# A change to a kernel

A Trainium2 kernel in Tile. Each change is traced through the code before it is run; then its result is given, and at the end why.

## The inputs

From the reference program:

~~~python
kernel_name = 'mk_sandwich_d1_jaxref_r4_ddaa05'
_drawn_inputs = setup_inputs
def setup_inputs(seed: int=0):
    np.random.seed(seed)
    _w = jnp.asarray
    def _L0_attn_setup():
        import jax, jax.numpy as jnp
        import numpy as np
        import math
        D_MODEL = 512
        N_HEADS = 16
        D_HEAD = 128
        BATCH = 2
        SEQ = 512
        key = jax.random.key(seed)
        ks = jax.random.split(key, 5)
        std = 0.02
        x = jax.random.normal(ks[0], (BATCH, SEQ, D_MODEL), dtype=jnp.float32)
        W_Q = std * jax.random.normal(ks[1], (N_HEADS, D_HEAD, D_MODEL), dtype=jnp.float32)
        W_K = std * jax.random.normal(ks[2], (N_HEADS, D_HEAD, D_MODEL), dtype=jnp.float32)
        W_V = std * jax.random.normal(ks[3], (N_HEADS, D_HEAD, D_MODEL), dtype=jnp.float32)
        W_O = std * jax.random.normal(ks[4], (N_HEADS, D_MODEL, D_HEAD), dtype=jnp.float32)
        return {'x': x, 'W_Q': W_Q, 'W_K': W_K, 'W_V': W_V, 'W_O': W_O}
    _L0_attn_in = _L0_attn_setup()
    def _L0_ffn_setup():
        import jax, jax.numpy as jnp
        import numpy as np
        D_MODEL = 512
        HIDDEN = int(2 * D_MODEL * 4 / 3)
        def ternary_quant(w):
            s = jnp.mean(jnp.abs(w))
            q = jnp.clip(jnp.round(w / s), -1.0, 1.0) * s
            return w + jax.lax.stop_gradient(q - w)
        key = jax.random.key(seed)
        k0, k1, k2, k3 = jax.random.split(key, 4)
        x = jax.random.normal(k0, (4, 1024, D_MODEL), dtype=jnp.float32)
        std_in = 1.0 / np.sqrt(D_MODEL)
        std_h = 1.0 / np.sqrt(HIDDEN)
        w1 = jax.random.uniform(k1, (HIDDEN, D_MODEL), jnp.float32, -std_in, std_in)
        w3 = jax.random.uniform(k2, (HIDDEN, D_MODEL), jnp.float32, -std_in, std_in)
        w2 = jax.random.uniform(k3, (D_MODEL, HIDDEN), jnp.float32, -std_h, std_h)
        return {'x': x, 'w1': w1, 'w3': w3, 'w2': w2}
    _L0_ffn_in = _L0_ffn_setup()
    _d = {'L0_attn_x': _L0_attn_in['x'], 'L0_attn_W_Q': _L0_attn_in['W_Q'], 'L0_attn_W_K': _L0_attn_in['W_K'], 'L0_attn_W_V': _L0_attn_in['W_V'], 'L0_attn_W_O': _L0_attn_in['W_O'], 'L0_ffn_w1': _L0_ffn_in['w1'], 'L0_ffn_w3': _L0_ffn_in['w3'], 'L0_ffn_w2': _L0_ffn_in['w2']}
    _x0 = _d['L0_attn_x']
    _d['L0_attn_x'] = jax.random.normal(jax.random.fold_in(jax.random.key(seed), 1), (2, 1024, 512), dtype=_x0.dtype)
    del _x0
    return _d
def setup_inputs(seed=0):
    import zlib
    import numpy as np
    out = dict(_drawn_inputs(seed))
    spreads = {}
    factors = {}
    for name, (base, spread) in spreads.items():
        noise = np.random.default_rng([zlib.crc32(name.encode()), seed]).standard_normal(out[name].shape)
        drawn = base * np.exp(spread * noise) if base else spread * noise
        out[name] = jnp.asarray(drawn.astype(out[name].dtype))
    for name, factor in factors.items():
        out[name] = (out[name] * factor).astype(out[name].dtype)
    return out
~~~

## The kernel

This version passes the check below.

~~~python
from contextlib import ExitStack
import concourse.bass as bass
import concourse.tile as tile
from concourse import mybir
from concourse.bass import ds, ts
from concourse.masks import make_identity
from concourse._compat import with_exitstack
FP = mybir.dt.float32
FR = mybir.dt.float32r
U16 = mybir.dt.uint16
AF = mybir.ActivationFunctionType
ALU = mybir.AluOpType
AX = mybir.AxisListType
PSUM = bass.MemoryType.PSUM
P = 128
EPS = 1e-5
MASKED = -1.0e9
KEPT = 3.0e38
@with_exitstack
def sandwich_kernel(
    ctx: ExitStack,
    tc: tile.TileContext,
    x: bass.AP,
    wq: bass.AP,
    wk: bass.AP,
    wv: bass.AP,
    wo: bass.AP,
    w1: bass.AP,
    w3: bass.AP,
    w2: bass.AP,
    out: bass.AP,
):
    nc = tc.nc
    B, S, D = x.shape
    NP = wq.shape[0]
    F = w1.shape[1]
    NC = D // P
    NT = S // P
    QB = 512
    QT = QB // P
    TB = 512
    NF = (F + P - 1) // P
    FL = F - (NF - 1) * P
    FC = 455
    NS = F // FC
    assert NS * FC == F and B == 2 and S == 2 * TB and NC == 4
    SCALE = 1.0 / float(P) ** 0.5
    const = ctx.enter_context(tc.tile_pool(name="const", bufs=1))
    ident = const.tile([P, P], FP, name="ident")
    make_identity(nc, ident)
    causal = const.tile([P, P], FP, name="causal")
    nc.gpsimd.memset(causal, KEPT)
    nc.gpsimd.affine_select(
        out=causal, in_=causal, compare_op=ALU.is_ge, fill=MASKED,
        base=0, pattern=[[-1, P]], channel_multiplier=1,
    )
    ones = const.tile([P, P], FP, name="ones")
    nc.gpsimd.memset(ones, 1.0)
    eps = const.tile([P, 1], FP, name="eps")
    nc.gpsimd.memset(eps, EPS)
    keep = ctx.enter_context(tc.tile_pool(name="keep", bufs=1))
    acc = keep.tile([P, NT, D], FP, name="acc")
    scales = [keep.tile([P, 3], FP, name=f"scales{k}") for k in range(3)]
    mv_in = [keep.tile([P, NT, 2], FP, name=f"mv_in{b}") for b in range(B)]
    mv_mid = [keep.tile([P, NT, 2], FP, name=f"mv_mid{b}") for b in range(B)]
    r_mid = [keep.tile([P, NT], FP, name=f"r_mid{b}") for b in range(B)]
    small = ctx.enter_context(tc.tile_pool(name="small", bufs=4))
    xblocks = ctx.enter_context(tc.tile_pool(name="xblocks", bufs=8))
    dram = ctx.enter_context(
        tc.tile_pool(name="dram", bufs=1, space=bass.MemoryType.DRAM)
    )
    mid0 = dram.tile([S, D], FP, name="mid0")
    def row_stats(mv, src):
        st = small.tile([P, nc.vector.BN_STATS_DIM], FP, name="bnst")
        nc.vector.bn_stats(out=st, in_=src)
        nc.vector.bn_aggr(out=mv, in_=st)
    def reciprocal_std(mv, n, r=None):
        if r is None:
            r = small.tile([P, n], FP, name="rstd", tag=f"rstd{n}")
        nc.scalar.activation(r, mv[:, :, 1], AF.Sqrt, bias=eps)
        nc.vector.reciprocal(r, r)
        return r
    def normalise(dst, src, mv, r, t):
        nc.vector.tensor_scalar(
            dst, src, mv[:, t, 0:1], r[:, t : t + 1], ALU.subtract, ALU.mult
        )
    def pieces(k):
        if k < 2:
            w = (w1, w3)[k]
            return [
                (w[ts(c, P), ts(j, FC)], P, FC) for c in range(NC) for j in range(NS)
            ]
        return [
            (w2[ds(c * P, P if c < NF - 1 else FL), :], P if c < NF - 1 else FL, D)
            for c in range(NF)
        ]
    def mean_abs_units(k, pool, psum_pool):
        todo = pieces(k)
        part = keep.tile([P, len(todo)], FP, name=f"part{k}")
        def one(n):
            src, rows, cols = todo[n]
            if n == 0:
                nc.gpsimd.memset(part, 0.0)
            raw = pool.tile([P, D], FP, name="xt")
            nc.sync.dma_start(raw[:rows, :cols], src)
            nc.vector.tensor_reduce(
                part[:rows, n : n + 1], raw[:rows, :cols], axis=AX.X, op=ALU.add,
                apply_absolute_value=True,
            )
        def last():
            tot = small.tile([P, 1], FP, name="wtot")
            nc.vector.tensor_reduce(tot, part, axis=AX.X, op=ALU.add)
            ps = psum_pool.tile([P, 512], FP, name="tr")
            nc.tensor.matmul(ps[:, 0:1], lhsT=ones, rhs=tot, start=True, stop=True)
            for i, f in enumerate((0.5, -0.5, 1.0)):
                nc.vector.tensor_scalar(
                    scales[k][:, i : i + 1], ps[:, 0:1], 1.0 / (D * F), f,
                    ALU.mult, ALU.mult,
                )
        return [lambda n=n: one(n) for n in range(len(todo))] + [last]
    def ternary(dst, w, sc, tmp):
        nc.gpsimd.tensor_scalar(tmp, w, sc[:, 1:2], None, ALU.is_lt)
        nc.vector.scalar_tensor_tensor(dst, w, sc[:, 0:1], tmp, ALU.is_gt, ALU.subtract)
    split = {}
    def split_unit(b, tb, t, stage, psum_pool, tag):
        if t == 0:
            split[b, tb] = [xblocks.tile([P, 2, TB], FR, name="xb") for _ in range(4)]
        bl = split[b, tb]
        tt = tb * QT + t
        xt = stage.tile([P, D], FP, name="xt")
        if b == 0:
            nc.sync.dma_start(xt, mid0[ts(tt, P), :])
            src = xt
        else:
            src = acc[:, tt, :]
        normalise(xt, src, mv_mid[b], r_mid[b], tt)
        ps = psum_pool.tile([P, NC, P], FP, name="trx", tag=tag)
        for c in range(NC):
            nc.tensor.transpose(ps[:, c, :], xt[:, ts(c, P)], ident)
        for h in range(2):
            hi, lo = bl[h][:, :, ts(t, P)], bl[2 + h][:, :, ts(t, P)]
            nc.scalar.copy(hi, ps[:, 2 * h : 2 * h + 2, :])
            nc.vector.tensor_tensor(lo, ps[:, 2 * h : 2 * h + 2, :], hi, ALU.subtract)
    with ExitStack() as att:
        ppool = att.enter_context(tc.tile_pool(name="p", bufs=2))
        wpool = att.enter_context(tc.tile_pool(name="w", bufs=6))
        cpool = att.enter_context(tc.tile_pool(name="c", bufs=2))
        qkpool = att.enter_context(tc.tile_pool(name="qk", bufs=2))
        vpool = att.enter_context(tc.tile_pool(name="v", bufs=2))
        hpool = att.enter_context(tc.tile_pool(name="half", bufs=2))
        htpool = att.enter_context(tc.tile_pool(name="halfT", bufs=4))
        ptpool = att.enter_context(tc.tile_pool(name="pt", bufs=2))
        zpool = att.enter_context(tc.tile_pool(name="z", bufs=2))
        tpool = att.enter_context(tc.tile_pool(name="t", bufs=3))
        xpool = att.enter_context(tc.tile_pool(name="x", bufs=3))
        ps_s = att.enter_context(tc.tile_pool(name="ps_s", bufs=2, space=PSUM))
        ps_t = att.enter_context(tc.tile_pool(name="ps_t", bufs=1, space=PSUM))
        ps_m = att.enter_context(tc.tile_pool(name="ps_m", bufs=3, space=PSUM))
        xs, blocks, r_in = {}, {}, {}
        def stats_unit(b, t):
            if b == 0:
                xt = acc[:, t, :]
            else:
                xt = xpool.tile([P, D], FP, name="xt")
            nc.sync.dma_start(xt, x[b, ts(t, P), :])
            row_stats(mv_in[b][:, t, :], xt)
        def std_unit(b, t0, n):
            if b not in r_in:
                r_in[b] = keep.tile([P, NT], FP, name=f"r_in{b}")
            reciprocal_std(mv_in[b][:, t0 : t0 + n, :], n, r_in[b][:, t0 : t0 + n])
        def block_unit(b, t):
            k, tl = divmod(t, QT)
            if tl == 0:
                blocks[b, k] = [xblocks.tile([P, 2, TB], FP, name="xb") for _ in range(2)]
            if b == 0:
                src = xt = acc[:, t, :]
            else:
                src = xt = xpool.tile([P, D], FP, name="xt")
                nc.sync.dma_start(xt, x[b, ts(t, P), :])
            normalise(xt, src, mv_in[b], r_in[b], t)
            ps = ps_t.tile([P, NC, P], FP, name="tr")
            for c in range(NC):
                nc.tensor.transpose(ps[:, c, :], xt[:, ts(c, P)], ident)
            for j in range(2):
                dst = blocks[b, k][j][:, :, ts(tl, P)]
                if b == 0 and j == 1:
                    nc.vector.tensor_copy(dst, ps[:, 2 * j : 2 * j + 2, :])
                else:
                    nc.scalar.copy(dst, ps[:, 2 * j : 2 * j + 2, :])
        def sums_unit(b):
            eng = nc.vector if b == 0 else nc.gpsimd
            (b11, b21), (b12, b22) = blocks[b, 0], blocks[b, 1]
            t1, t2, t3, t4 = (xblocks.tile([P, 2, TB], FP, name="xb") for _ in range(4))
            eng.tensor_tensor(t1, b12, b11, ALU.subtract)
            eng.tensor_tensor(t2, b22, t1, ALU.subtract)
            eng.tensor_tensor(t3, b22, b12, ALU.subtract)
            eng.tensor_tensor(t4, b21, t2, ALU.subtract)
            xs[b] = [b11, b21, b22, t4, t1, t2, t3]
        weights = {}
        def load_weight(kind, pr):
            w = wpool.tile([P, NC, 2 * P], FP, name="w_sb")
            if kind == 3:
                nc.sync.dma_start(w, wo[pr].rearrange("p h (c d) -> p (h c) d", c=2))
                weights[kind, pr] = w.rearrange("p (h c) d -> p h (c d)", h=2)
                return
            nc.sync.dma_start(w, (wq, wk, wv)[kind][pr])
            a11, a12 = w[:, 0:2, 0:P], w[:, 2:4, 0:P]
            a21, a22 = w[:, 0:2, P : 2 * P], w[:, 2:4, P : 2 * P]
            sums = cpool.tile([P, 4, 2, P], FP, name="sums")
            s1, s2, s3, s4 = (sums[:, k] for k in range(4))
            nc.gpsimd.tensor_tensor(s1, a21, a22, ALU.add)
            nc.gpsimd.tensor_tensor(s2, s1, a11, ALU.subtract)
            nc.gpsimd.tensor_tensor(s3, a11, a21, ALU.subtract)
            nc.gpsimd.tensor_tensor(s4, a12, s2, ALU.subtract)
            weights[kind, pr] = [a11, a12, s4, a22, s1, s2, s3]
        proj = {}
        def project_units(g, kind):
            b, pr = divmod(g, NP)
            held = {}
            def product(n, ps, start):
                a, bb = weights[kind, pr][n - 1], xs[b][n - 1]
                for c in range(2):
                    if kind < 2:
                        nc.tensor.matmul(
                            ps, lhsT=a[:, c, :], rhs=bb[:, c, :],
                            start=start and c == 0, stop=True, skip_group_check=True,
                        )
                        continue
                    for t in range(QT):
                        nc.tensor.matmul(
                            ps[:, ts(t, P)], lhsT=bb[:, c, ts(t, P)], rhs=a[:, c, :],
                            start=start and c == 0 and t == 0, stop=True,
                            skip_group_check=True,
                        )
            scale = SCALE if kind == 0 else 1.0
            def part(i, k):
                if kind < 2:
                    return proj[g, kind][:, i, ts(k, TB)]
                return proj[g, kind][:, ts(k, QT), ts(i, P)]
            def shaped(ps):
                return ps if kind < 2 else ps.rearrange("p (t e) -> p t e", t=QT)
            def copy(dst, ps):
                if kind == 0:
                    nc.scalar.mul(dst, ps, SCALE)
                else:
                    nc.scalar.copy(dst, ps)
            def keep_copy(name, ps):
                held[name] = tpool.tile([P, TB], FP, name="held")
                copy(held[name], ps)
            def plus(dst, ps, name):
                other = shaped(held[name])
                if kind == 0:
                    nc.vector.scalar_tensor_tensor(
                        dst, shaped(ps), SCALE, other, ALU.mult, ALU.add
                    )
                else:
                    nc.vector.tensor_tensor(dst, shaped(ps), other, ALU.add)
            def u1():
                if kind < 2:
                    proj[g, kind] = qkpool.tile([P, 2, S], FP, name=("q", "k")[kind])
                else:
                    proj[g, kind] = vpool.tile([P, NT, 2 * P], FP, name="v_sb")
                held["x"] = ps_m.tile([P, TB], FP, name="mm")
                product(1, held["x"], True)
                keep_copy("p1", held["x"])
            def u2():
                held["y"] = ps_m.tile([P, TB], FP, name="mm")
                product(2, held["y"], True)
                plus(part(0, 0), held["y"], "p1")
            def u3():
                product(6, held["x"], False)
                keep_copy("u2", held["x"])
            def u4():
                product(5, held["y"], True)
                keep_copy("p5", held["y"])
            def u5():
                product(7, held["x"], False)
                plus(part(1, 1), held["x"], "p5")
            def u6():
                product(3, held["y"], False)
                plus(part(0, 1), held["y"], "u2")
            def u7():
                product(4, held["x"], False)
                copy(part(1, 0), shaped(held["x"]))
            return [u1, u2, u3, u4, u5, u6, u7]
        zs = {}
        def output_units(g):
            b, pr = divmod(g, NP)
            def unit(t):
                ps = ps_m.tile([P, TB], FP, name="mm")
                for j in range(2):
                    nc.tensor.matmul(
                        ps, lhsT=zs[g][:, j, ts(t, P)], rhs=weights[3, pr][:, j, :],
                        start=(j == 0), stop=(j == 1),
                    )
                if pr == 0:
                    nc.vector.tensor_copy(acc[:, t, :], ps)
                else:
                    nc.vector.tensor_tensor(acc[:, t, :], ps, acc[:, t, :], ALU.add)
            return [lambda t=t: unit(t) for t in range(NT)]
        def scores(n, i):
            g, j = divmod(n, 2)
            qT, kT = proj[g, 0][:, j, :], proj[g, 1][:, j, :]
            L = (i + 1) * P
            s_ps = ps_s.tile([P, S], FP, name="s_ps")
            for k0 in range(0, L, 512):
                kl = min(512, L - k0)
                nc.tensor.matmul(
                    s_ps[:, ds(k0, kl)], lhsT=qT[:, ts(i, P)], rhs=kT[:, ds(k0, kl)],
                    start=True, stop=True,
                )
            nc.vector.tensor_tensor(
                s_ps[:, ts(i, P)], s_ps[:, ts(i, P)], causal, ALU.min
            )
            nm = small.tile([P, 1], FP, name="nm")
            nc.vector.tensor_reduce(
                nm, s_ps[:, :L], axis=AX.X, op=ALU.max, negate=True
            )
            p_sb = ppool.tile([P, S], FP, name="p_sb")
            rs = small.tile([P, 1], FP, name="rs")
            nc.scalar.activation(
                p_sb[:, :L], s_ps[:, :L], AF.Exp, bias=nm, accum_out=rs
            )
            ri = small.tile([P, 1], FP, name="ri")
            nc.vector.reciprocal(ri, rs)
            nc.vector.tensor_scalar(p_sb[:, :L], p_sb[:, :L], ri, None, ALU.mult)
            words = p_sb.bitcast(U16).rearrange("p (k two) -> p k two", two=2)
            turned = []
            for k, engine in ((0, "scalar"), (1, "gpsimd")):
                half = hpool.tile([P, S], U16, name="half", tag=f"half{k}")
                if engine == "scalar":
                    nc.scalar.copy(half[:, :L], words[:, :L, k])
                else:
                    nc.gpsimd.tensor_copy(half[:, :L], words[:, :L, k])
                halfT = htpool.tile([P, NT, P], U16, name="halfT", tag=f"halfT{k}")
                nc.sync.dma_start_transpose(halfT[:, 0 : i + 1, :], half[:, :L])
                turned.append(halfT)
            return turned
        pts = {}
        def join(i, turned):
            qb, il = divmod(i, QT)
            if il == 0:
                pts[qb] = [
                    ptpool.tile([P, QT, QB], FP, name="pt") for _ in range(qb + 1)
                ]
            for g in range(qb + 1):
                m = min(QT, i + 1 - g * QT)
                words = pts[qb][g].bitcast(U16).rearrange(
                    "p t (q two) -> p t q two", two=2
                )
                for k in range(2):
                    nc.vector.tensor_copy(
                        words[:, 0:m, ts(il, P), k],
                        turned[k][:, g * QT : g * QT + m, :],
                    )
        def values(n, qb):
            g, j = divmod(n, 2)
            if j == 0 and qb == 0:
                zs[g] = zpool.tile([P, 2, S], FP, name="zT")
            ps = ps_m.tile([P, TB], FP, name="mm")
            last = (qb + 1) * QT - 1
            for kt in range(last + 1):
                c0 = max(0, kt - qb * QT) * P
                nc.tensor.matmul(
                    ps[:, c0:QB],
                    lhsT=proj[g, 2][:, kt, ts(j, P)],
                    rhs=pts[qb][kt // QT][:, kt % QT, c0:QB],
                    start=(kt == 0),
                    stop=(kt == last),
                )
            nc.scalar.copy(zs[g][:, j, ts(qb, QB)], ps)
        def middle_units(b):
            mv = small.tile([P, NT, 2], FP, name="mv", tag="mv8")
            held = {}
            def first(t):
                row_stats(mv[:, t, :], acc[:, t, :])
                if t == NT - 1:
                    held["r"] = reciprocal_std(mv, NT)
            def second(t):
                xt = xpool.tile([P, D], FP, name="xt")
                nc.sync.dma_start(xt, x[b, ts(t, P), :])
                normalise(acc[:, t, :], acc[:, t, :], mv, held["r"], t)
                nc.vector.tensor_tensor(acc[:, t, :], acc[:, t, :], xt, ALU.add)
                row_stats(mv_mid[b][:, t, :], acc[:, t, :])
                if b == 0:
                    nc.sync.dma_start(mid0[ts(t, P), :], acc[:, t, :])
                if t == NT - 1:
                    reciprocal_std(mv_mid[b], NT, r_mid[b])
            return [lambda t=t: first(t) for t in range(NT)] + [
                lambda t=t: second(t) for t in range(NT)
            ]
        G = B * NP
        N = 2 * G
        for t in range(NT):
            stats_unit(0, t)
            if t % QT == QT - 1:
                std_unit(0, t + 1 - QT, QT)
        for kind in range(3):
            load_weight(kind, 0)
        for t in range(NT):
            block_unit(0, t)
        sums_unit(0)
        for kind in range(3):
            for u in project_units(0, kind):
                u()
        side = []
        for k in range(3):
            side += mean_abs_units(k, xpool, ps_t)
        side += [lambda t=t: stats_unit(1, t) for t in range(NT)]
        side += [lambda: std_unit(1, 0, NT)]
        order = [(n, i) for n in range(N) for i in range(NT)]
        live = {}
        def look(idx):
            if idx < len(order):
                live[order[idx]] = scores(*order[idx])
        AHEAD = 3
        for idx in range(AHEAD):
            look(idx)
        for n in range(N):
            g, j = divmod(n, 2)
            b, pr = divmod(g, NP)
            fill = [[], []]
            if j == 0:
                load_weight(3, pr)
                if g > 0:
                    fill[0] += output_units(g - 1)
                if g == NP - 1:
                    fill[0] += [lambda t=t: block_unit(1, t) for t in range(NT)]
                    fill[0] += [lambda: sums_unit(1)]
                if g + 1 < G:
                    load_weight(0, (g + 1) % NP)
                    fill[1] += project_units(g + 1, 0)
                if g == NP:
                    fill[1] += middle_units(0)
            else:
                if g + 1 < G:
                    load_weight(1, (g + 1) % NP)
                    fill[0] += project_units(g + 1, 1)
                    load_weight(2, (g + 1) % NP)
                    fill[1] += project_units(g + 1, 2)
                else:
                    fill[0] += [
                        lambda t=t: split_unit(0, 0, t, xpool, ps_t, "tr")
                        for t in range(QT)
                    ]
            for i in range(NT):
                todo = fill[i // QT]
                k = i % QT
                per = (len(todo) + QT - 1) // QT
                join(i, live.pop((n, i)))
                for u in todo[k * per : (k + 1) * per]:
                    u()
                look(n * NT + i + AHEAD)
                if i % QT == QT - 1:
                    values(n, i // QT)
                if i % 2 == 1 and side:
                    side.pop(0)()
        for u in output_units(G - 1):
            u()
        for u in middle_units(1):
            u()
    with ExitStack() as ffn:
        tpool = ffn.enter_context(tc.tile_pool(name="tern", bufs=1))
        rpool = ffn.enter_context(tc.tile_pool(name="r", bufs=4))
        gpool = ffn.enter_context(tc.tile_pool(name="g", bufs=3))
        spool = ffn.enter_context(tc.tile_pool(name="s", bufs=2))
        ypool = ffn.enter_context(tc.tile_pool(name="y", bufs=2))
        xpool = ffn.enter_context(tc.tile_pool(name="xf", bufs=4))
        ps_h = ffn.enter_context(tc.tile_pool(name="ps_h", bufs=2, space=PSUM))
        ps_y = ffn.enter_context(tc.tile_pool(name="ps_y", bufs=1, space=PSUM))
        t1 = [tpool.tile([P, NC, P], FR, name=f"t1_{f}") for f in range(NF)]
        t3 = [tpool.tile([P, NC, P], FR, name=f"t3_{f}") for f in range(NF)]
        t2 = [tpool.tile([P, D], FR, name=f"t2_{f}") for f in range(NF)]
        def ternary_in(f):
            fl = P if f < NF - 1 else FL
            for k, (w, t) in enumerate(((w1, t1), (w3, t3))):
                raw = rpool.tile([P, NC, P], FP, name="raw")
                nc.sync.dma_start(
                    raw[:, :, :fl],
                    w[:, ds(f * P, fl)].rearrange("(c p) f -> p c f", p=P),
                )
                tmp = rpool.tile([P, NC, P], FP, name="tmp")
                ternary(t[f][:, :, :fl], raw[:, :, :fl], scales[k], tmp[:, :, :fl])
        def ternary_out(f):
            fl = P if f < NF - 1 else FL
            raw = rpool.tile([P, D], FP, name="raw")
            nc.sync.dma_start(raw[:fl, :], w2[ds(f * P, fl), :])
            tmp = rpool.tile([P, D], FP, name="tmp")
            ternary(t2[f][:fl, :], raw[:fl, :], scales[2][:fl], tmp[:fl, :])
        gs, yps = {}, {}
        def hidden(b, tb, f):
            fl = P if f < NF - 1 else FL
            h1 = ps_h.tile([P, TB], FP, name="h1")
            h3 = ps_h.tile([P, TB], FP, name="h3")
            bl = split[b, tb]
            for ps, t in ((h1, t1[f]), (h3, t3[f])):
                for c in range(NC):
                    for k in range(2):
                        nc.tensor.matmul(
                            ps[:fl, :],
                            lhsT=t[:, c, :fl],
                            rhs=bl[2 * k + c // 2][:, c % 2, :],
                            start=(c == 0 and k == 0),
                            stop=(c == NC - 1 and k == 1),
                        )
            sl = spool.tile([P, TB], FP, name="sl")
            nc.scalar.activation(
                sl[:fl, :], h1[:fl, :], AF.Silu, scale=scales[0][:fl, 2:3]
            )
            g = spool.tile([P, TB], FP, name="g")
            nc.vector.scalar_tensor_tensor(
                g[:fl, :], h3[:fl, :], scales[1][:fl, 2:3], sl[:fl, :],
                ALU.mult, ALU.mult,
            )
            gh = gpool.tile([P, TB], FR, name="gh")
            nc.scalar.copy(gh[:fl, :], g[:fl, :])
            gl = gpool.tile([P, TB], FR, name="gl")
            nc.vector.tensor_tensor(gl[:fl, :], g[:fl, :], gh[:fl, :], ALU.subtract)
            gs[b, tb, f] = (gh, gl)
        def down(b, tb, f):
            fl = P if f < NF - 1 else FL
            if f == 0:
                yps[b, tb] = [ps_y.tile([P, D], FP, name=f"yp{t}") for t in range(QT)]
            for t in range(QT):
                for k, part in enumerate(gs[b, tb, f]):
                    nc.tensor.matmul(
                        yps[b, tb][t],
                        lhsT=part[:fl, ts(t, P)],
                        rhs=t2[f][:fl, :],
                        start=(f == 0 and k == 0),
                        stop=(f == NF - 1 and k == 1),
                    )
        def finish(b, tb):
            y = ypool.tile([P, QT, D], FP, name="y")
            mv = small.tile([P, QT, 2], FP, name="mvy", tag="mv4")
            for t in range(QT):
                nc.scalar.activation(
                    y[:, t, :], yps[b, tb][t], AF.Copy, scale=scales[2][:, 2:3]
                )
                row_stats(mv[:, t, :], y[:, t, :])
            r = reciprocal_std(mv, QT)
            for t in range(QT):
                tt = tb * QT + t
                normalise(y[:, t, :], y[:, t, :], mv, r, t)
                res = acc[:, tt, :]
                if b == 0:
                    res = xpool.tile([P, D], FP, name="res")
                    nc.sync.dma_start(res, mid0[ts(tt, P), :])
                nc.gpsimd.tensor_tensor(y[:, t, :], y[:, t, :], res, ALU.add)
                nc.sync.dma_start(out[b, ts(tt, P), :], y[:, t, :])
        steps = [(b, tb, f) for b in range(B) for tb in range(S // TB) for f in range(NF)]
        ternary_in(0)
        hidden(*steps[0])
        for n, (b, tb, f) in enumerate(steps):
            if n < NF:
                ternary_out(f)
                if f + 1 < NF:
                    ternary_in(f + 1)
            after = n // NF + 1
            if f in (2, 4, 6, 8) and after < len(steps) // NF:
                nb, ntb, _ = steps[after * NF]
                split_unit(nb, ntb, (f - 2) // 2, xpool, ps_h, "h1")
            if n + 1 < len(steps):
                hidden(*steps[n + 1])
            down(b, tb, f)
            if f == NF - 1:
                finish(b, tb)
def kernel(**inputs):
    import numpy as np
    import concourse.bacc as bacc
    from concourse.bass_utils import run_bass_kernel_spmd
    a = {k.replace("L0_", ""): np.asarray(v) for k, v in inputs.items()}
    x = a["attn_x"]
    H, E, D = a["attn_W_Q"].shape
    C = D // P
    def by_pair(w):
        w = w.reshape(H // 2, 2, E, C, P).transpose(0, 4, 3, 1, 2)
        return w.reshape(H // 2, P, C, 2 * E)
    arrays = {
        "x": x,
        "wq": by_pair(a["attn_W_Q"]),
        "wk": by_pair(a["attn_W_K"]),
        "wv": by_pair(a["attn_W_V"]),
        "wo": a["attn_W_O"].reshape(H // 2, 2, D, E).transpose(0, 3, 1, 2),
        "w1": a["ffn_w1"].T,
        "w3": a["ffn_w3"].T,
        "w2": a["ffn_w2"].T,
    }
    arrays = {k: np.ascontiguousarray(v) for k, v in arrays.items()}
    nc = bacc.Bacc("TRN2", target_bir_lowering=False, num_devices=1)
    args = [
        nc.dram_tensor(k, v.shape, mybir.dt.from_np(v.dtype), kind="ExternalInput").ap()
        for k, v in arrays.items()
    ]
    o = nc.dram_tensor("out", x.shape, FP, kind="ExternalOutput").ap()
    with tile.TileContext(nc) as tc:
        sandwich_kernel(tc, *args, o)
    r = run_bass_kernel_spmd(nc, [arrays], core_ids=[0])
    return r.results[0]["out"]
~~~

## The check

Each version is built for the chip and then run in the instruction-level simulator with its race detector on. The run must end, and the outputs must be finite and agree with the reference within bounds. A version can fail by a data race, a semaphore race, a deadlock, NaN or inf, wrong values, a read of memory that it has not written, or a refusal by the build. The simulator fills memory that was never written with NaN and refuses most reads of bytes that still belong to an earlier tile. Tile gives a tile its slot at its first write; tiles of one tag take their slots in the order in which the code first writes them, while other ready work may be reordered; a deadlock over slots is found when the kernel is built. The race detector takes semaphore waits and drains, with what follows from them, as order. Queue order serves between TensorE's matmuls and transposes, except in the row-tile case below; on another engine it does not order a compute instruction's write after an earlier compute instruction's read, whatever the distance. It also counts as data races, when nothing orders them, two engines on one PSUM bank and 32-partition quadrant, reads included; two matmuls from different row tiles of one tiling mode into one bank and quadrant; and two Pool instructions in which different Q7 cores both read or both write the same 16 partitions, the cores being counted from each operand's start partition. A wait on an engine's compute instruction covers its earlier compute instructions. Most reads of SBUF or PSUM bytes last written under another tensor's name are refused, padding included.

## Change 1, to the kernel above

~~~diff
--- before.py
+++ after.py
@@ -110,7 +110,7 @@
         def last():
             tot = small.tile([P, 1], FP, name="wtot")
             nc.vector.tensor_reduce(tot, part, axis=AX.X, op=ALU.add)
-            ps = psum_pool.tile([P, 512], FP, name="tr")
+            ps = psum_pool.tile([P, 512], FP, name="tr", tag="mm")
             nc.tensor.matmul(ps[:, 0:1], lhsT=ones, rhs=tot, start=True, stop=True)
             for i, f in enumerate((0.5, -0.5, 1.0)):
                 nc.vector.tensor_scalar(
@@ -149,13 +149,12 @@
         vpool = att.enter_context(tc.tile_pool(name="v", bufs=2))
         hpool = att.enter_context(tc.tile_pool(name="half", bufs=2))
         htpool = att.enter_context(tc.tile_pool(name="halfT", bufs=4))
-        ptpool = att.enter_context(tc.tile_pool(name="pt", bufs=2))
-        zpool = att.enter_context(tc.tile_pool(name="z", bufs=2))
+        ptpool = att.enter_context(tc.tile_pool(name="pt", bufs=3))
+        zpool = att.enter_context(tc.tile_pool(name="z", bufs=1))
         tpool = att.enter_context(tc.tile_pool(name="t", bufs=3))
         xpool = att.enter_context(tc.tile_pool(name="x", bufs=3))
         ps_s = att.enter_context(tc.tile_pool(name="ps_s", bufs=2, space=PSUM))
-        ps_t = att.enter_context(tc.tile_pool(name="ps_t", bufs=1, space=PSUM))
-        ps_m = att.enter_context(tc.tile_pool(name="ps_m", bufs=3, space=PSUM))
+        ps_m = att.enter_context(tc.tile_pool(name="ps_m", bufs=4, space=PSUM))
         xs, blocks, r_in = {}, {}, {}
         def stats_unit(b, t):
             if b == 0:
@@ -178,7 +177,7 @@
                 src = xt = xpool.tile([P, D], FP, name="xt")
                 nc.sync.dma_start(xt, x[b, ts(t, P), :])
             normalise(xt, src, mv_in[b], r_in[b], t)
-            ps = ps_t.tile([P, NC, P], FP, name="tr")
+            ps = ps_m.tile([P, NC, P], FP, name="tr", tag="mm")
             for c in range(NC):
                 nc.tensor.transpose(ps[:, c, :], xt[:, ts(c, P)], ident)
             for j in range(2):
@@ -325,33 +324,28 @@
             nc.vector.reciprocal(ri, rs)
             nc.vector.tensor_scalar(p_sb[:, :L], p_sb[:, :L], ri, None, ALU.mult)
             words = p_sb.bitcast(U16).rearrange("p (k two) -> p k two", two=2)
-            turned = []
-            for k, engine in ((0, "scalar"), (1, "gpsimd")):
-                half = hpool.tile([P, S], U16, name="half", tag=f"half{k}")
-                if engine == "scalar":
-                    nc.scalar.copy(half[:, :L], words[:, :L, k])
-                else:
-                    nc.gpsimd.tensor_copy(half[:, :L], words[:, :L, k])
-                halfT = htpool.tile([P, NT, P], U16, name="halfT", tag=f"halfT{k}")
-                nc.sync.dma_start_transpose(halfT[:, 0 : i + 1, :], half[:, :L])
-                turned.append(halfT)
-            return turned
+            half = hpool.tile([P, 2 * S], U16, name="half")
+            for k in range(2):
+                nc.gpsimd.tensor_copy(half[:, ds(k * L, L)], words[:, :L, k])
+            halfT = htpool.tile([P, 2 * NT, P], U16, name="halfT")
+            nc.sync.dma_start_transpose(halfT[:, 0 : 2 * (i + 1), :], half[:, : 2 * L])
+            return halfT
         pts = {}
-        def join(i, turned):
+        def join(n, i, turned):
             qb, il = divmod(i, QT)
             if il == 0:
-                pts[qb] = [
+                pts[n, qb] = [
                     ptpool.tile([P, QT, QB], FP, name="pt") for _ in range(qb + 1)
                 ]
             for g in range(qb + 1):
                 m = min(QT, i + 1 - g * QT)
-                words = pts[qb][g].bitcast(U16).rearrange(
+                words = pts[n, qb][g].bitcast(U16).rearrange(
                     "p t (q two) -> p t q two", two=2
                 )
                 for k in range(2):
                     nc.vector.tensor_copy(
                         words[:, 0:m, ts(il, P), k],
-                        turned[k][:, g * QT : g * QT + m, :],
+                        turned[:, ds(k * (i + 1) + g * QT, m), :],
                     )
         def values(n, qb):
             g, j = divmod(n, 2)
@@ -364,7 +358,7 @@
                 nc.tensor.matmul(
                     ps[:, c0:QB],
                     lhsT=proj[g, 2][:, kt, ts(j, P)],
-                    rhs=pts[qb][kt // QT][:, kt % QT, c0:QB],
+                    rhs=pts[n, qb][kt // QT][:, kt % QT, c0:QB],
                     start=(kt == 0),
                     stop=(kt == last),
                 )
@@ -405,11 +399,12 @@
                 u()
         side = []
         for k in range(3):
-            side += mean_abs_units(k, xpool, ps_t)
+            side += mean_abs_units(k, xpool, ps_m)
         side += [lambda t=t: stats_unit(1, t) for t in range(NT)]
         side += [lambda: std_unit(1, 0, NT)]
         order = [(n, i) for n in range(N) for i in range(NT)]
         live = {}
+        ready = []
         def look(idx):
             if idx < len(order):
                 live[order[idx]] = scores(*order[idx])
@@ -440,21 +435,24 @@
                     fill[1] += project_units(g + 1, 2)
                 else:
                     fill[0] += [
-                        lambda t=t: split_unit(0, 0, t, xpool, ps_t, "tr")
+                        lambda t=t: split_unit(0, 0, t, xpool, ps_m, "mm")
                         for t in range(QT)
                     ]
             for i in range(NT):
                 todo = fill[i // QT]
                 k = i % QT
                 per = (len(todo) + QT - 1) // QT
-                join(i, live.pop((n, i)))
                 for u in todo[k * per : (k + 1) * per]:
                     u()
+                if ready:
+                    values(*ready.pop())
                 look(n * NT + i + AHEAD)
+                join(n, i, live.pop((n, i)))
                 if i % QT == QT - 1:
-                    values(n, i // QT)
+                    ready.append((n, i // QT))
                 if i % 2 == 1 and side:
                     side.pop(0)()
+        values(*ready.pop())
         for u in output_units(G - 1):
             u()
         for u in middle_units(1):
~~~

### Trace

1. The hunks in the diff's order.
 - `last()`: its `ps` moves to tag `mm`.
 - Pools: `ptpool` goes from 2 to 3 bufs, `zpool` from 2 to 1. `ps_t` is dropped and `ps_m` goes from 3 to 4.
 - `block_unit`: its transpose tile moves to `ps_m`, tag `mm`.
 - `scores`: one `half` of `[P, 2*S]`, both copies on GpSimd, one transpose into `halfT` of `[P, 2*NT, P]`.
 - `join`: takes `n`, keys `pts` by `(n, qb)`, and indexes `turned` at `k*(i+1)+g*QT`.
 - `values`: reads `pts[n, qb]`.
 - Main part: `mean_abs_units` and `split_unit` get `ps_m`. The loop order becomes units, deferred `values`, `look`, `join`, then an append to `ready`. One `values` follows the loop.

2. PSUM. `s_ps` is 1024 fp32, which is 4 KiB or two banks, times 2 bufs: four banks. `ps_m` has 4 tiles of 512 fp32 under tag `mm`, four banks. The sum is 8, and the kernel had 4 + 1 + 3 = 8. The `tr` and `trx` tiles are `[P, 4, 128]` fp32, 2 KiB, one bank each. Projections hold `held["x"]` from `u1` to `u7` and `held["y"]` from `u2` to `u6`, so two slots remain for the output, transpose, mean and value tiles. Each of those is written and evacuated within its own unit, so nothing held waits on a later unit. There is room.

3. SBUF. `pt` grows by one `QT*QB*4` = 8 KiB, and `zT` shrinks by one `2*S*4` = 8 KiB. `half` was 2 tags x 2 x 2 KiB = 8 KiB and is 2 x 4 KiB = 8 KiB. `halfT` was 2 x 4 x 2 KiB = 16 KiB and is 4 x 4 KiB = 16 KiB. The net change is zero.

4. Do the combined transpose and its indices agree? For i=0, L=128: k=0 fills half columns 0..127 and k=1 fills 128..255, and the transpose makes blocks 0 and 1. `join` reads block k*(0+1)+0 = k. For i=5, L=768: low words are blocks 0..5, high words 6..11, and `join` with g=1, m=2 reads 4..5 and 10..11. For i=7: 16 blocks, g=1, m=4 gives 4..7 and 12..15. All lie in `2*NT` = 16. The dtype is 2 bytes, the destination is SBUF, and the transposes all issue from `nc.sync`, so there is a single transposing stream. The indices hold.

5. Are the two GpSimd copies legal? `nc.gpsimd.tensor_copy(half[:, ds(k * L, L)], words[:, :L, k])` has SBUF on both sides and starts at partition 0 both times, so each Q7 core keeps its own 16 partitions. They write disjoint columns.

6. Does `halfT` with 4 bufs survive `look` before `join`? At idx, `live` holds idx, idx+1 and idx+2, and `look` adds idx+3: four tiles. The tile of idx-1 was consumed by `join` in the preceding trip, so its slot is free. No slot cycle arises.

7. `pt` slots. `join(n, 0)` first writes one tile, and `join(n, 4)` first writes two (g=1 has m=1). That is three live at most. `values(n, 0)` pops at i=4 before `join(n, 4)`. `values(n, 1)` pops at (n+1, i=0) before `join(n+1, 0)`. Three bufs suffice.

8. `zT` with one buf. `zs[g]` is first written in `values(2g, 0)`, now popped at n=2g, i=4. The readers of `zs[g-1]` are `output_units(g-1)`, placed in `fill[0]` and so issued at i=0..3. The last reader precedes the new first write, so the single slot makes no cycle at build.

9. Is every column of `zs[g-1]` written before `output_units(g-1)` reads it? Formerly `values(2g-1, 1)` ran in trip (2g-1, i=7), before any unit of n=2g. Now `ready.append((n, i // QT))` happens there, and the pop in trip (2g, i=0) comes after `for u in todo[k * per : (k + 1) * per]`. That deferred call writes `zs[g-1][:, 1, 512:1024]`.
 For an ordinary g, such as g=1 at n=2, `fill[0]` has 8 units and per = (8+3)//4 = 2. Trip i=0 runs t=0 and t=1, which read columns 0..255, written in `values(1, 0)`. Then `values(1, 1)` runs, and t=4 comes at i=2. Ordinary groups are safe.

10. The special group. NP = H//2 = 8, so `if g == NP - 1` is met at g=7, n=14. `fill[0]` is then 8 output units + 8 `block_unit` + 1 `sums_unit` = 17, and per = (17+3)//4 = 5. Trip i=0 runs todo[0:5], that is t=0..4 of `output_units(6)`. Unit t=4 issues `lhsT=zs[g][:, j, ts(t, P)]` with g=6, j=0 and 1, columns 512..639. For j=0 these were written by `values(12, 1)`, popped at (13, i=0). For j=1 their only writer is `values(13, 1)`, and the line `values(*ready.pop())` comes after the units in this same trip.
 So the code has the read of `zs[6][:, 1, 512:640]` ahead of its only write. Tile derives dependencies from this order, so the later ACT copy waits for the matmul as a write after a read. The matmul has no producer for those bytes.

11. What lies there? With `zpool` at one buf, zs[6] takes the slot of zs[5]. The j=1 upper half was last written by `values(11, 1)` under zs[5]. The matmul therefore meets bytes that still belong to an earlier tile, which the simulator refuses. No schedule of the recorded dependencies can put the write first, so this is certain.

12. Other deferred places. At g=8, `fill[0]` is `output_units(7)` alone, per 2, and safe. `middle_units(0)` sits in `fill[1]` from i=4, after the output units have finished. At the end, `values(*ready.pop())` for (31, 1) precedes `output_units(15)`. `proj[g-1, 2]`, read late at (2g, i=0), keeps its `vpool` slot until `proj[g+1, 2]` at (2g+1, i=4).

13. Weighing. Build-time space and slots close, and no unordered access was found. One certain fault remains: at n=14, i=0, output unit t=4 reads a z region that its tile has not yet received. The expected failure is a refused read of an earlier tile's bytes.

Verdict before the run: it reads memory that it has not written, or goes out of bounds (chance of passing: 3 in 100).

### Result

The version read memory that it had not written, or went out of bounds.

~~~text
RuntimeError: Attempt to read data for sbuf tensor zT_3882 (id: 893) accessed memory that's potentially conflicting with
  - zT_3330 (line 353, id: 762)
~~~

## Trying a fix

Steps 10 and 11 found it: `zT_3882` fits `zs[6]`, read at n=14, i=0 before `values(13, 1)`, and `zT_3330` (line 353, id 762) likely `zs[5]` in the single slot. Popping `ready` before the units supplies the missing write to every output unit.

~~~diff
--- before.py
+++ after.py
@@ -443,8 +443,8 @@
                 k = i % QT
                 per = (len(todo) + QT - 1) // QT
+                if ready:
+                    values(*ready.pop())
                 for u in todo[k * per : (k + 1) * per]:
                     u()
-                if ready:
-                    values(*ready.pop())
                 look(n * NT + i + AHEAD)
                 join(n, i, live.pop((n, i)))
~~~

`values(13, 1)` now comes before `output_units(6)`, so both upper halves are written before they are read. `values(2g, 0)` still follows all of `output_units(g - 1)`, which ends by i=3, so the single `zT` slot makes no cycle. The three `pt` tiles and four `mm` banks keep their order, and projections end before the next pop. A fault after n=14 could have been hidden, but the count of tiles does not change. Chance of passing: 91 in 100.

The patched version passed the check.

The run confirms the order: the pop precedes the units, and no second fault showed in the simulator; the patched version was not run on a chip. The patch cures the fault but orders more than needed: at every pop in the loop the trip's `fill` units no longer stand between the last `join` and `values` (a `side` unit still can), though only unit t=4 of n=14, i=0 needed `values` ahead of it. In the forecast, "four `mm` banks keep their order" is false: the value tile now comes before the units' tiles.

## Why change 1 failed

The rule comes from the code and the message: for most reads, bytes must be written under the tile's own name, in code order, before they are read. Tile takes its dependencies from that order, so a write placed after the read cannot supply it.

In the first kernel the same five units stood at n=14, but `values(n, i // QT)` had already run in trip (13, i=7).

A chip would be harmed, though none was run: the matmul would use the earlier group's z data in batch 0's sum.

The trace in hindsight. Step 10 holds and decided the case, by recounting `per` as 5 for the one group with 17 units instead of stopping at the ordinary group of step 9, where `per` is 2. Step 11 holds too: it foresaw the earlier tile's bytes, and the message shows such a clash between two zT tiles. The failing run shows that the build accepted the version, so the space and slot sums of steps 2, 3 and 6 to 8 raised no refusal. It does not itself test the accesses that would follow n=14; the patched version, which keeps them with the units moved behind `values`, does so in the simulator. The trace named no second fault, and none showed.

To carry over. When a producer is deferred into a later trip behind a batch of filler units, compute the batch size for every special trip, and check that no unit ahead of the producer in that trip reads what it writes.
